# A change to a kernel

A Trainium2 kernel in raw Bass. Each change is traced through the code before it is run; then its result is given, and at the end why.

## The inputs

From the reference program:

~~~python
kernel_name = 'mk_seq_postln_d2_jaxref_r8_9a7290'
~~~

The reference program's inputs, by name, type and shape:

~~~text
L0_attn_hidden_states: float32 [8, 512, 128]
L0_attn_Wq: float32 [128, 1024]
L0_attn_Wk: float32 [128, 1024]
L0_attn_Wv: float32 [128, 1024]
L0_attn_Wo: float32 [1024, 128]
L0_attn_rel_bias_table: float32 [32, 16]
L0_ffn_gate_W: float32 [128, 8]
L0_ffn_gate_b: float32 [8]
L0_ffn_W1: float32 [8, 128, 256]
L0_ffn_b1: float32 [8, 256]
L0_ffn_W2: float32 [8, 256, 128]
L0_ffn_b2: float32 [8, 128]
L0_ffn_ln_gamma: float32 [128]
L0_ffn_ln_beta: float32 [128]
L1_attn_qkv_w: float32 [128, 384]
L1_attn_qkv_b: float32 [384]
L1_attn_qn_scale: float32 [8]
L1_attn_qn_bias: float32 [8]
L1_attn_kn_scale: float32 [8]
L1_attn_kn_bias: float32 [8]
L1_attn_ttt_gate: float32 [128, 512]
L1_attn_ttt_val: float32 [128, 512]
L1_attn_ttt_proj: float32 [512, 128]
L1_attn_proj_w: float32 [128, 128]
L1_attn_proj_b: float32 [128]
L1_ffn_norm_weight: float32 [128]
L1_ffn_router_weight: float32 [16, 128]
L1_ffn_router_bias: float32 [16]
L1_ffn_fc1_weight: float32 [16, 512, 128]
L1_ffn_fc1_bias: float32 [16, 512]
L1_ffn_fc2_weight: float32 [16, 128, 512]
L1_ffn_fc2_bias: float32 [16, 128]
~~~

## The kernel

This version passes the check below. Parts that the changes do not touch are left out, as marked.

~~~python
from contextlib import ExitStack
import math
import numpy as np
import concourse.bass as bass
from concourse import mybir
from concourse.alu_op_type import AluOpType as ALU
F32 = mybir.dt.float32
F32R = mybir.dt.float32r
BF16 = mybir.dt.bfloat16
I32 = mybir.dt.int32
U32 = mybir.dt.uint32
ACT = mybir.ActivationFunctionType
AX = mybir.AxisListType
P = 128
D = 128
BATCH, SEQ = 8, 512
N_TOK = BATCH * SEQ
TILES = N_TOK // P
CHUNKS = N_TOK // 512
HEADS, D_KV = 16, 64
# ... lines 21 to 32 left out
class Core:
# ... lines 34 to 37 left out
    def sem(self, name):
        self.n += 1
        self.semaphores.append(self.nc.alloc_semaphore(f"{name}_{self.n}"))
        return self.semaphores[-1]
# ... lines 42 to 45 left out
    def sb(self, stack, name, shape, dt=F32):
        self.n += 1
        return stack.enter_context(self.nc.sbuf_tensor(f"{name}_{self.n}", shape, dt))
# ... lines 49 to 51 left out
def prepare(core, ins, keep):
    nc = core.nc
    x, ident, wo, bias = (keep[k] for k in ("x", "ident", "wo", "bias"))
# ... lines 55 to 58 left out
    keep["x_in"], keep["bias_in"], keep["wo_in"] = x_in, bias_in, wo_in = tuple(core.sem(n) for n in names)
    with ExitStack() as st:
        whole = [core.sb(st, n, [P, HEADS * D_KV]) for n in ("wq", "wk", "wv")]
        onehot = core.sb(st, "onehot", [BUCKETS, 2 * SEQ])
        table = core.sb(st, "table", [BUCKETS, HEADS])
        line = core.sb(st, "line", [HEADS, 2 * SEQ])
        line_ps = [core.ps(st, f"line_ps{i}", [HEADS, SEQ]) for i in range(2)]
        names = ("b_in", "zeroed", "line_done", "line_copied", "line_out", "w_hi_ready")
        b_in, zeroed, line_done, line_copied, line_out, w_hi_ready = (core.sem(n) for n in names)
        w_in = [core.sem(f"w_in{i}") for i in range(3)]
        block = st.enter_context(nc.Block())
        @block.sync
        def _(sp):
            sp.dma_start(onehot[:, :], ins["relpos_onehot"]).then_inc(b_in, 16)
            sp.dma_start(table[:, :], ins["L0_attn_rel_bias_table"]).then_inc(b_in, 16)
            for i, name in enumerate(("Wq", "Wk", "Wv")):
# ... lines 75 to 79 left out
            for h in range(HEADS):
                src = bass.AP(bias_line.tensor, h * 2 * SEQ, [[1, P], [1, BIAS_W]])
                sp.dma_start(bias[:, h, :], src).then_inc(bias_in, 16)
            for half in range(2):
                sp.dma_start(wo[half * D_KV:(half + 1) * D_KV, :, :], ins["L0_attn_Wo"].rearrange("(h p) d -> p h d", p=D_KV)).then_inc(wo_in, 16)
# ... lines 85 to 110 left out
def transpose_tokens(core, src, dst, ident):
    nc = core.nc
    with ExitStack() as st:
        bank = [core.ps(st, f"tt{i}", [P, 4, P]) for i in range(4)]
        turn_done, by_act, by_dve = core.sem("tt_done"), core.sem("tt_by_act"), core.sem("tt_by_dve")
        block = st.enter_context(nc.Block())
        @block.tensor
        def _(pe):
            for c in range(CHUNKS):
# ... lines 120 to 123 left out
                mm.then_inc(turn_done, 1)
        @block.scalar
        def _(act):
            for c in range(0, CHUNKS, 2):
                act.wait_ge(turn_done, c + 1)
                act.copy(dst[:, c * 512:(c + 1) * 512], bank[c % 4][:, :, :].rearrange("p a b -> p (a b)")).then_inc(by_act, 1)
        @block.vector
        def _(dve):
            for c in range(1, CHUNKS, 2):
                dve.wait_ge(turn_done, c + 1)
                dve.tensor_copy(dst[:, c * 512:(c + 1) * 512], bank[c % 4][:, :, :].rearrange("p a b -> p (a b)")).then_inc(by_dve, 1)
def transpose_parts(core, src, parts, ident):
    nc = core.nc
    hi, lo = parts
    with ExitStack() as st:
        bank = [core.ps(st, f"tp{i}", [P, 4, P]) for i in range(4)]
        turn_done, hi_ready, lo_ready = core.sem("tp_done"), core.sem("tp_hi"), core.sem("tp_lo")
        block = st.enter_context(nc.Block())
        @block.tensor
        def _(pe):
            for c in range(CHUNKS):
# ... lines 145 to 148 left out
                mm.then_inc(turn_done, 1)
        @block.scalar
        def _(act):
            for c in range(CHUNKS):
                act.wait_ge(turn_done, c + 1)
                act.copy(hi[:, c * 512:(c + 1) * 512], flat(bank[c % 4][:, :, :])).then_inc(hi_ready, 1)
        @block.vector
        def _(dve):
            for c in range(CHUNKS):
                dve.wait_ge(hi_ready, c + 1)
                dve.tensor_tensor(lo[:, c * 512:(c + 1) * 512], flat(bank[c % 4][:, :, :]), hi[:, c * 512:(c + 1) * 512].bitcast(F32),
                                  ALU.subtract).then_inc(lo_ready, 1)
PASSES = ((0, 0), (0, 1), (1, 0))
def attention(core, keep):
    nc = core.nc
    x, ident, wo, bias = (keep[k] for k in ("x", "ident", "wo", "bias"))
    wq, wk, wv = keep["wq_parts"], keep["wk_parts"], keep["wv_parts"]
    x_in, bias_in, wo_in = keep["x_in"], keep["bias_in"], keep["wo_in"]
    QT = SEQ // P
    PAIRS = HEADS // 2
    STEPS = PAIRS * BATCH
    GROUP = 4
    GW = GROUP * D_KV
    with ExitStack() as st:
        two = lambda name, shape, dt=F32: [core.sb(st, f"{name}{i}", shape, dt) for i in range(2)]
        rows = core.sb(st, "rows", [P, QT, D])
        xT = two("xT", [P, SEQ], F32R)
        q, k = ([two(f"{n}_{i}", [P, SEQ], F32R) for i in range(2)] for n in "qk")
        prob = [two(f"prob_{i}", [P, QT, SEQ]) for i in range(2)]
# ... lines 178 to 193 stand in the diff
                step(r, 0, r, False)
            with eng.Fori(1, BATCH - 1) as b:
                for r in range(PAIRS):
                    step(PAIRS * b + r, b, r, False)
            for r in range(PAIRS):
                step(STEPS - PAIRS + r, BATCH - 1, r, True)
            for r in range(2):
                step(STEPS + r, BATCH, r, True)
        is_step = lambda s: not isinstance(s, int) or 0 <= s < STEPS
        after = lambda s, n: not isinstance(s, int) or s >= n
# ... lines 204 to 234 stand in the diff
                pe.wait_ge(staged, b + 1)
                for j in range(QT):
                    mm = pe.transpose(misc_ps[0][:, tile_of(j)], rows[:, j, :], ident[:, :])
                mm.then_inc(x_turned, 1)
            def project(to, w, r):
                for n, (u, v) in enumerate(PASSES):
                    mm = pe.matmul(to[:, :], wide(w[u], r), xT[v][:, :], start=(n == 0), stop=(n == 2))
                mm.then_inc(qk_done, 1)
            def make_values(b, n, m):
                group, first = n // 2, n % 2 * 2
                for t in range(2):
                    for i, (u, v) in enumerate(PASSES):
                        mm = pe.matmul(misc_ps[m][:, t * GW:(t + 1) * GW], xT[u][:, tile_of(first + t)], wv[v][:, group * GW:(group + 1) * GW],
                                       start=(i == 0), stop=(i == 2))
                mm.then_inc(val_done, 1)
            def scores(s, p, i):
                if i == 0:
                    pe.wait_ge(qk_lo, 2 * s + 2)
                if after(s, 1) or i >= 1:
                    pe.wait_ge(scored, 8 * s + 2 * i)
                for n, (u, v) in enumerate(PASSES):
                    for a in range(2):
                        mm = pe.matmul(score_ps[a][:, :], q[p][u][head(a), tile_of(i)], k[p][v][head(a), :], start=(n == 0), stop=(n == 2))
                mm.then_inc(score_done, 1)
# ... lines 259 to 265 stand in the diff
                    mm = pe.transpose(turn_ps[g % 2][:, tile_of(t)], prob[p][a][:, t, tile_of(c)], ident[:, :])
                mm.then_inc(turn_done, 1)
            def context(back, r, a):
                if after(back, 1) or a:
                    pe.wait_ge(ctx_ready, 2 * back + a)
                if a == 0 and r % 2 == 0:
                    pe.wait_ge(val_lo, (back - r) + r + 2)
                for c in range(QT):
                    pe.wait_ge(turned_lo, 8 * back + QT * a + c + 1)
                    for n in range(2):
                        mm = pe.matmul(ctx_ps[:, :], val[r // 2 % 2][:, c, r % 2 * 2 + a, :], probT[n][:, c, :],
                                       start=(c == 0 and n == 0), stop=(c == QT - 1 and n == 1))
# ... lines 278 to 288 stand in the diff
                now, turns, sums = is_step(s), after(s, 1) and is_step(back), after(s, 2) and is_step(earlier)
                br = (r - 1) % PAIRS
                if now:
                    scores(s, p, 0)
                if turns:
                    turn(back, 1 - p, 0)
                    turn(back, 1 - p, 1)
                if now:
                    for n, m in value_pairs(r):
                        make_values(b, n, m)
                    if r == PAIRS - 1 and not last:
                        turn_rows(b + 1)
                if sums:
                    add_head(earlier, b if r >= 2 else b - 1, (r - 2) % PAIRS, 1)
                if now:
                    scores(s, p, 1)
                if turns:
                    turn(back, 1 - p, 2)
                    turn(back, 1 - p, 3)
                if now and not (last and r == PAIRS - 1):
                    if r == PAIRS - 1:
                        pe.wait_ge(x_lo, b + 2)
                    elif r == PAIRS - 2:
                        pe.wait_ge(val_lo, PAIRS * b + PAIRS)
                    else:
                        pe.wait_ge(val_lo, PAIRS * b + r + 1)
                    project(misc_ps[1], wq, (r + 1) % PAIRS)
                    project(misc_ps[0], wk, (r + 1) % PAIRS)
                if now:
                    scores(s, p, 2)
                if turns:
# ... lines 320 to 322 left out
                if now:
                    scores(s, p, 3)
                if turns:
                    turn(back, 1 - p, 6)
                    turn(back, 1 - p, 7)
                    if isinstance(s, int) and s == 1:
# ... lines 329 to 332 left out
            pe.wait_ge(x_lo, 1)
# ... lines 334 to 337 left out
        def _(act):
            def copy_rows(b):
                act.wait_ge(x_turned, b + 1)
                act.copy(xT[0][:, :], misc_ps[0][:, :]).then_inc(x_hi, 1)
            def copy_qk(s, p, j):
                act.wait_ge(qk_done, 2 * s + j + 1)
                if j == 0 and after(s, 2):
                    act.wait_ge(score_done, QT * (s - 1))
                act.copy((q, k)[j][p][0][:, :], misc_ps[1 - j][:, :]).then_inc(qk_hi, 1)
            def copy_values(b, n, m):
                group = 4 * b + n // 2
                act.wait_ge(val_done, PAIRS * b + n + 1)
                if after(group, 2):
                    act.wait_ge(ctx_done, 4 * (group - 1))
                first = n % 2 * 2
                act.copy(val[n // 2 % 2][:, first:first + 2, :, 0:D_KV], misc_ps[m][:, :].rearrange("p (t h d) -> p t h d", t=2, h=GROUP)).then_inc(val_hi, 1)
            def turn(back, g):
                act.wait_ge(turn_done, 8 * back + g + 1)
                if g % QT == 0 and (g or after(back, 1)):
                    act.wait_ge(ctx_done, 2 * back + g // QT)
                act.copy(probT[0][:, g % QT, :], turn_ps[g % 2][:, :]).then_inc(turned_hi, 1)
            def copy_context(back, a):
                act.wait_ge(ctx_done, 2 * back + a + 1)
                if after(back, 1):
                    act.wait_ge(sum_done, 2 * back + a - 1)
                act.copy(ctxT[a][:, :], ctx_ps[:, :]).then_inc(ctx_ready, 1)
            def exps(s, p, i, a):
                act.wait_ge(scored, 8 * s + 2 * i + a + 1)
                act.activation(prob[p][a][:, i, :], prob[p][a][:, i, :], ACT.Exp, bias=negmax[p][:, i, a:a + 1], scale=-1.0,
                               accum_out=total[p][:, i, a:a + 1]).then_inc(exp_done, 1)
            def step(s, b, r, last):
                p, back, earlier = r % 2, s - 1, s - 2
                now, turns, sums = is_step(s), after(s, 1) and is_step(back), after(s, 2) and is_step(earlier)
# ... lines 371 to 377 stand in the diff
                            turn(back, 2 * i + a)
                        if now:
                            exps(s, p, i, a)
                    if now and i == 0:
                        for n, m in value_pairs(r):
                            copy_values(b, n, m)
                        if r == PAIRS - 1 and not last:
                            copy_rows(b + 1)
                    if now and i == 1 and not (last and r == PAIRS - 1):
                        copy_qk(s + 1, 1 - p, 0)
                        copy_qk(s + 1, 1 - p, 1)
                if now:
                    exps(s, p, 2, 0)
                    exps(s, p, 2, 1)
                if turns:
                    copy_context(back, 0)
                    turn(back, 4)
                    turn(back, 5)
                for a in range(2):
                    if turns:
                        turn(back, 6 + a)
                    if now:
# ... lines 400 to 405 left out
        def _(dve):
            def rest_of_rows(b):
                dve.wait_ge(x_hi, b + 1)
                dve.tensor_tensor(xT[1][:, :], misc_ps[0][:, :], xT[0][:, :].bitcast(F32), ALU.subtract).then_inc(x_lo, 1)
            def rest_of_qk(s, p, j):
                dve.wait_ge(qk_hi, 2 * s + j + 1)
                t = (q, k)[j][p]
                dve.tensor_tensor(t[1][:, :], misc_ps[1 - j][:, :], t[0][:, :].bitcast(F32), ALU.subtract).then_inc(qk_lo, 1)
            def rest_of_values(b, n, m):
                dve.wait_ge(val_hi, PAIRS * b + n + 1)
                first = n % 2 * 2
                t = val[n // 2 % 2][:, first:first + 2, :, :]
                dve.tensor_tensor(t[:, :, :, D_KV:], misc_ps[m][:, :].rearrange("p (t h d) -> p t h d", t=2, h=GROUP), t[:, :, :, 0:D_KV].bitcast(F32),
                                  ALU.subtract).then_inc(val_lo, 1)
            def score(s, p, i, a, h):
                if a == 0:
                    dve.wait_ge(score_done, QT * s + i + 1)
                    dve.memset(carrier[0:1, i:i + 1], 0.0)
                first = i * P
                dve.tensor_tensor_reduce(prob[p][a][:, i, :], score_ps[a][:, :], bias[:, h, first:first + SEQ][:, ::-1], -1.0, 3.0e38,
                                         ALU.add, ALU.min, negmax[p][:, i, a:a + 1]).then_inc(scored, 1)
# ... lines 427 to 442 stand in the diff
                        score(s, p, i, 1, 2 * r + 1)
                    if turns:
                        rest_of_turn(back, 2 * i)
                        rest_of_turn(back, 2 * i + 1)
                    if i == 0:
                        if now:
                            for n, m in value_pairs(r):
# ... lines 450 to 468 stand in the diff
                if now:
                    score(s, p, 3, 0, 2 * r)
                    score(s, p, 3, 1, 2 * r + 1)
# ... lines 472 to 485 stand in the diff
    ORDER = (0, 1, 3, 2)
    with ExitStack() as st:
        sq = [core.sb(st, f"ln_sq{i}", [P, G, D]) for i in range(2)]
        tot, var = core.sb(st, "ln_tot", [P, TILES]), core.sb(st, "ln_var", [P, TILES])
        std, inv = core.sb(st, "ln_std", [P, TILES]), core.sb(st, "ln_inv", [P, TILES])
        summed, meaned, centred, last_centred, squared, var_ready, var_eps, std_ready, inv_ready, scaled = (core.sem("ln_" + n) for n in (
            "summed", "meaned", "centred", "last_centred", "squared", "var_ready", "var_eps", "std_ready", "inv_ready", "scaled"))
        block = st.enter_context(nc.Block())
        tiles = [slice(g * G, (g + 1) * G) for g in range(GROUPS)]
        wide = lambda v, g: v[:, tiles[g]].unsqueeze(2).to_broadcast([P, G, D])
        @block.vector
        def _(dve):
            for g in range(GROUPS):
                dve.tensor_reduce(tot[:, tiles[g]], src[:, tiles[g], :], AX.X, ALU.add).then_inc(summed, 1)
                dve.wait_ge(summed, g + 1)
                dve.tensor_scalar(tot[:, tiles[g]], tot[:, tiles[g]], 1.0 / D, None, ALU.mult).then_inc(meaned, 1)
            dve.wait_ge(meaned, GROUPS)
            dve.tensor_tensor(dst[:, tiles[3], :], src[:, tiles[3], :], wide(tot, 3), ALU.subtract).then_inc(last_centred, 1)
            for k, g in enumerate(ORDER):
                dve.wait_ge(squared, k + 1)
                dve.tensor_reduce(var[:, tiles[g]], sq[k % 2][:, :, :], AX.X, ALU.add).then_inc(var_ready, 1)
# ... lines 507 to 509 left out
            dve.reciprocal(inv[:, :], std[:, :]).then_inc(inv_ready, 1)
            dve.wait_ge(inv_ready, 1)
            dve.wait_ge(centred, 2)
            for g in (0, 1):
                dve.tensor_tensor(dst[:, tiles[g], :], dst[:, tiles[g], :], wide(inv, g), ALU.mult).then_inc(scaled, 1)
        @block.scalar
        def _(act):
            for k, g in enumerate(ORDER):
# ... lines 518 to 526 left out
            act.wait_ge(inv_ready, 1)
            for t in range(3 * G, 4 * G):
                act.activation(dst[:, t, :], dst[:, t, :], ACT.Copy, scale=inv[:, t:t + 1])
        @block.gpsimd
        def _(pool):
# ... lines 532 to 535 left out
            pool.wait_ge(inv_ready, 1)
            pool.tensor_tensor(dst[:, tiles[2], :], dst[:, tiles[2], :], wide(inv, 2), ALU.mult).then_inc(scaled, 1)
def steps(eng, step, total, lag, peel, period=2):
    for n in range(peel):
        step(n, n % period)
    with eng.Fori(peel // period, total // period) as i:
        for p in range(period):
            step(period * i + p, p)
    for n in range(total, total + lag):
# ... lines 545 to 548 left out
def gates_0(core, ins, keep):
    nc = core.nc
    xT, hot, top = keep["xT"], keep["hot"], keep["top"]
    with ExitStack() as st:
# ... lines 553 to 557 left out
        logits_done, did, exp_done, rank_ready = (core.sem(n) for n in ("logits_done", "did", "exp_done", "rank_ready"))
        block = st.enter_context(nc.Block())
        over = lambda v: v.unsqueeze(2).to_broadcast([P, TILES, E_0])
        along = lambda v: v[:, :].unsqueeze(1).to_broadcast([P, TILES, E_0])
# ... lines 562 to 572 left out
        def _(act):
            act.wait_ge(did, 3)
            act.activation(w[:, :, :], w[:, :, :], ACT.Exp).then_inc(exp_done, 1)
        @block.vector
        def _(dve):
# ... lines 578 to 587 left out
            dve.wait_ge(exp_done, 1)
            then(dve.tensor_reduce(m[:, :], w[:, :, :], AX.X, ALU.add))
            then(dve.reciprocal(r[:, :], m[:, :]))
# ... lines 591 to 603 left out
def places_0(core, keep):
    nc = core.nc
    hot, top, source, weight, expert, home = (keep[k] for k in ("hot", "top", "source", "weight", "expert", "home"))
    R, S, K = 2, SLOT_TILES, SLOT_GROUPS
    with ExitStack() as st:
        ones, before = core.sb(st, "ones", [P, P]), core.sb(st, "before", [P, P])
        token, lane, tile_no = core.sb(st, "token", [P, TILES]), core.sb(st, "lane", [P, P]), core.sb(st, "tile_no", [P, S])
        carry_t, carry_e = core.sb(st, "carry_t", [P, R * E_0, TILES]), core.sb(st, "carry_e", [P, R, E_0])
        total, run, slot = (core.sb(st, n, [P, R * E_0, TILES]) for n in ("total", "run", "slot"))
# ... lines 613 to 621 left out
        ones_ready, const_ready, counted, did, tiled, weighed, turned_back = (core.sem(n) for n in (
# ... lines 623 to 626 left out
        def _(pool):
# ... lines 628 to 639 left out
            for i in range(R):
                pool.wait_ge(tiled, i + 1)
                pool.tensor_tensor(what[i][:, :, 1, :], in_tile[i][:, :, :], top[:, i, :].unsqueeze(2).to_broadcast([P, TILES, S]),
# ... lines 643 to 659 left out
        def _(dve):
# ... lines 661 to 670 left out
            then(dve.tensor_copy(apart(total), by_expert(total_ps)))
            dve.wait_ge(const_ready, CONSTS)
            then(dve.tensor_tensor_scan(flat(run[:, :, :]), flat(carry_t[:, :, :]), flat(total[:, :, :]), 0.0, ALU.mult, ALU.add))
# ... lines 674 to 690 left out
            for i in range(R):
                then(dve.tensor_tensor(in_tile[i][:, :, :], high[:, i, :].unsqueeze(2).to_broadcast([P, TILES, S]),
                                       tile_no[:, :].unsqueeze(1).to_broadcast([P, TILES, S]), ALU.is_equal))
                dve.tensor_tensor(in_lane[i][:, :, :], low[:, i, :].unsqueeze(2).to_broadcast([P, TILES, P]),
                                  lane[:, :].unsqueeze(1).to_broadcast([P, TILES, P]), ALU.is_equal).then_inc(tiled, 1)
# ... lines 696 to 709 left out
def experts_0(core, keep, i):
# ... lines 711 to 714 left out
    IN_W, OUT_W = table.shape[1], result.shape[1]
    G, F, RING = PAIR, H_0 // P, 4
    GROUPS = SLOT_GROUPS
    with ExitStack() as st:
# ... lines 719 to 722 left out
        one, spare = core.sb(st, "one", [P, 1]), core.sb(st, "spare", [P, RING])
# ... lines 724 to 726 left out
        (one_ready, ids_ready, x_turned, x_ready, rest_ready, h_done, hs_ready, h_turned, hT_ready, y_done, y_ready, row_ready) = (core.sem(n) for n in names)
        gathered, sent = [core.sem(f"gathered{j}") for j in range(RING)], [core.sem(f"sent{j}") for j in range(RING)]
# ... lines 729 to 744 left out
        def _(pool):
            pool.memset(one[:, :], 1.0).then_inc(one_ready, 1)
            pool.wait_ge(one_ready, 1)
            if i == 0:
                pool.wait_ge(keep["x_out"], 16)
            def step(n, p):
                if not live(n):
                    return
                if again(n, RING):
                    pool.wait_ge(x_turned, n - RING + 1)
                    pool.wait_ge(rest_ready, n - RING + 1)
                pool.tensor_copy(ids[p][:, :], source[:, i, bass.ds(G * n, G)]).then_inc(ids_ready, 1)
                pool.wait_ge(ids_ready, n + 1)
                pool.tensor_tensor(spare[:, p:p + 1], one[:, :], one[:, :], ALU.mult)
                for g in range(G):
                    pool.indirect_dma_start(out=xg[p][:, g, :], out_offset=None, in_=table,
                                            in_offset=bass.IndirectOffsetOnAxis(ap=ids[p][:, g:g + 1], axis=0)).then_inc(gathered[p], 16)
            run(pool, step)
        @block.tensor
        def _(pe):
            if i == 0:
                pe.wait_ge(keep["w_in"], 96)
            def step(n, p):
                if live(n):
# ... lines 769 to 773 left out
                    mm.then_inc(x_turned, 1)
# ... lines 775 to 806 left out
        def _(act):
            def step(n, p):
                if live(n):
                    act.wait_ge(x_turned, n + 1)
# ... lines 811 to 824 left out
        def _(dve):
            if i == 0:
                dve.wait_ge(keep["w_in"], 96)
            def step(n, p):
                m, q = n - 1, (p - 1) % 2
                if live(m):
# ... lines 831 to 834 left out
                    dve.tensor_tensor(hs[q][:, :, :], h_ps[q][:, :].rearrange("p (g h) -> p g h", g=G),
                                      b1[:, bass.ds(e, 1), :].to_broadcast([P, G, H_0]), ALU.add).then_inc(hs_ready, 1)
                m, q, r = n - 3, (p - 1) % 2, (p - 3) % RING
                if live(m):
# ... lines 839 to 842 left out
                    dve.tensor_tensor(y[q][:, :, :], y_ps[q][:, 0:G * D].rearrange("p (g d) -> p g d", g=G),
                                      b2[:, bass.ds(e, 1), :].to_broadcast([P, G, D]), ALU.add).then_inc(y_ready, 1)
# ... lines 845 to 850 left out
                    for g in range(G):
                        last = dve.scalar_tensor_tensor(row[r][:, g, OUT_W - D:], y[q][:, g, :], weight[:, i, bass.ds(G * m + g, 1)],
                                                        rest[r][:, g, :], ALU.mult, ALU.add)
                    last.then_inc(row_ready, 1)
            run(dve, step)
        @block.sync
        def _(sp):
            def step(n, p):
                m, r = n - 3, (p - 3) % RING
                if live(m):
                    sp.wait_ge(row_ready, m + 1)
                    sp.dma_start(result.rearrange("(j p) w -> p j w", p=P)[:, bass.ds(G * m, G), :], row[r][:, :, :]).then_inc(sent[r], 16)
# ... lines 863 to 865 left out
def finish_0(core, keep, gamma, beta):
    nc = core.nc
    x = keep["x"]
    GROUPS, G = 4, TILES // 4
    with ExitStack() as st:
# ... lines 871 to 873 left out
        mean, var, std, inv = ([core.sb(st, f"{n}{i}", [P, TILES]) for i in range(2)] for n in ("fmean", "fvar", "fstd", "finv"))
        did, finished = core.sem("fdid"), core.sem("finished")
        fetched = [core.sem(f"fetched{g}") for g in range(GROUPS)]
        centred, squared, var_ready, rooted, inv_ready = ([core.sem(f"{n}{i}") for i in range(2)] for n in (
# ... lines 878 to 883 left out
        def _(pool):
            for t in range(TILES):
                pool.indirect_dma_start(out=f[:, t, :], out_offset=None, in_=keep["last_rows"],
                                        in_offset=bass.IndirectOffsetOnAxis(ap=keep["home"][:, t:t + 1], axis=0)).then_inc(fetched[t // G], 16)
        @block.vector
        def _(dve):
# ... lines 890 to 903 left out
            def invert(k, g):
                dve.wait_ge(rooted[k], g + 1)
                dve.reciprocal(inv[k][:, tiles[g]], std[k][:, tiles[g]]).then_inc(inv_ready[k], 1)
            then(dve.tensor_tensor(plus[:, :, :], x[:, :, :], along(beta, TILES), ALU.add))
            for g in range(GROUPS + 1):
# ... lines 909 to 917 left out
                if g < GROUPS:
                    invert(0, g)
                    dve.wait_ge(inv_ready[0], g + 1)
# ... lines 921 to 925 left out
        def _(act):
# ... lines 927 to 934 left out
            for g in range(GROUPS + 1):
# ... lines 936 to 941 left out
                if g >= 1:
                    act.wait_ge(inv_ready[1], g)
                    for t in range((g - 1) * G, g * G):
                        act.activation(x[:, t, :], f[:, t, :], ACT.Copy, scale=inv[1][:, t:t + 1]).then_inc(finished, 1)
# ... lines 946 to 948 left out
def ffn_0(core, ins, keep):
# ... lines 950 to 954 left out
    with ExitStack() as st:
# ... lines 956 to 962 left out
        keep["w_in"], keep["x_out"] = w_in, x_out = core.sem("w_in"), core.sem("x_out")
        keep["gw"], keep["gb"], keep["g_in"] = gw, gb, g_in = core.sb(st, "gw", [P, E_0]), core.sb(st, "gb", [P, E_0]), core.sem("g_in")
# ... lines 965 to 986 left out
TTT_HEADS, HD = 16, 8
# ... lines 988 to 991 left out
def qkv(core, ins, keep):
    nc = core.nc
    xT, qk, v = keep["xT"], keep["qk"], keep["v"]
    GROUPS, G = 8, TILES // 8
    with ExitStack() as st:
# ... lines 997 to 1000 left out
        inv = core.sb(st, "inv", [P, TILES, 2 * TTT_HEADS])
        qk_ps = [core.ps(st, f"qk_ps{i}", [P, SEQ]) for i in range(6)]
        v_ps = [core.ps(st, f"v_ps{i}", [P, SEQ]) for i in range(2)]
        laid, mm_done, biased, squared, summed, rooted, did_a, did_b = (core.sem(n) for n in (
            "laid", "mm_done", "biased", "squared", "summed", "rooted", "did_a", "did_b"))
        eps_done, inv_ready, v_biased = (core.sem(n) for n in ("eps_done", "inv_ready", "v_biased"))
        v_done, v_copied = core.sem("v_done"), core.sem("v_copied")
        block = st.enter_context(nc.Block())
        group = lambda g: slice(g * G, (g + 1) * G)
        def finish(eng, g, did):
            heads = qk[:, group(g), :].rearrange("p t (h d) -> p (t h) d", d=HD)
            wide = lambda v: v[:, group(g), :].rearrange("p t h -> p (t h)").unsqueeze(2).to_broadcast([P, G * 2 * TTT_HEADS, HD])
            eng.wait_ge(inv_ready, g + 1)
            eng.tensor_tensor(heads, heads, wide(inv), ALU.mult).then_inc(did, 1)
            for k, (other, op) in enumerate(((scale, ALU.mult), (shift, ALU.add))):
                eng.wait_ge(did, 3 * (g // 2) + k + 1)
                eng.tensor_tensor(qk[:, group(g), :], qk[:, group(g), :], other[:, :].unsqueeze(1).to_broadcast([P, G, 2 * D]), op).then_inc(did, 1)
# ... lines 1018 to 1030 left out
        def _(dve):
            dve.wait_ge(p_in, 96)
            for g in range(GROUPS + 2):
# ... lines 1034 to 1038 left out
                if k >= 0:
# ... lines 1040 to 1042 left out
                    dve.reciprocal(inv[:, group(k), :], norm[:, group(k), :]).then_inc(inv_ready, 1)
# ... lines 1044 to 1067 left out
        def _(pool):
            pool.wait_ge(p_in, 96)
            for i, wide in enumerate((scale, shift, scale, shift)):
                half = wide[:, (i // 2) * D:(i // 2 + 1) * D].rearrange("p (h d) -> p h d", d=HD)
                pool.tensor_copy(half, small[:, i, :].unsqueeze(1).to_broadcast([P, TTT_HEADS, HD])).then_inc(laid, 1)
            pool.wait_ge(laid, 4)
            for g in range(GROUPS):
                pool.wait_ge(v_copied, g + 1)
                pool.tensor_tensor(v[:, group(g), :], v[:, group(g), :],
                                   b[:, 2 * D:].unsqueeze(1).to_broadcast([P, G, D]), ALU.add).then_inc(v_biased, 1)
# ... lines 1078 to 1081 left out
def ttt_grads(core, keep, grad_ps):
# ... lines 1083 to 1086 left out
    RING = 4
    with ExitStack() as st:
        sb = lambda name, shape: [core.sb(st, f"{name}{i}", shape) for i in range(2)]
        parts = lambda name, shape: [core.sb(st, f"{name}_{half}", shape, F32R) for half in ("hi", "lo")]
# ... lines 1091 to 1100 left out
        (kT_staged, k_staged, u_done, v_done, sg_ready, v_copied, s_ready, h_ready, c_ready, slope_ready, w_ready,
         h_turned, hT_ready, pred_done, dp_ready, dp_turned, dpT_ready, dh_done, du_ready, dv_ready,
         dwp_done, dwg_done, dwv_done, dpT_hi, w_hi, w_lo) = (core.sem(n) for n in names)
# ... lines 1104 to 1108 left out
        def _(pool):
            def step(n, r):
                p = r % 2
                if live(n):
                    if again(n):
                        pool.wait_ge(v_done, n - 1)
                    for k in range(2):
                        pool.tensor_copy(kTs[p][k][:, :], kT[k][:, bass.ds(n * P, P)]).then_inc(kT_staged, 1)
                l = n - 2
                if live(l):
                    if again(l):
                        pool.wait_ge(dwv_done, l - 1)
                    pool.tensor_copy(ks[p][:, :], qk[:, bass.ds(l, 1), D:2 * D].rearrange("p a d -> p (a d)")).then_inc(k_staged, 1)
# ... lines 1122 to 1130 left out
        def _(pe):
# ... lines 1132 to 1136 left out
            def step(n, r):
# ... lines 1138 to 1172 left out
                if live(o):
                    pe.wait_ge(k_staged, o + 1)
                    pe.wait_ge(du_ready, o + 1)
                    pe.matmul(dwg_ps[:, :], ks[q][:, :], du[q][:, :], start=isinstance(o, int) and o == 0,
                              stop=isinstance(o, int) and o == TILES - 1, skip_group_check=True).then_inc(dwg_done, 1)
                    pe.wait_ge(dv_ready, o + 1)
                    pe.matmul(dwv_ps[:, :], ks[q][:, :], dv[q][:, :], start=isinstance(o, int) and o == 0,
                              stop=isinstance(o, int) and o == TILES - 1, skip_group_check=True).then_inc(dwv_done, 1)
            run(pe, step)
        @block.scalar
        def _(act):
            for whole, (hi, _) in trained:
                act.copy(hi[:, :], whole[:, :]).then_inc(w_hi, 1)
# ... lines 1186 to 1209 left out
        def _(dve):
            for k, (whole, (hi, lo)) in enumerate(trained):
                dve.wait_ge(w_hi, k + 1)
                dve.tensor_tensor(lo[:, :], whole[:, :], hi[:, :].bitcast(F32), ALU.subtract).then_inc(w_lo, 1)
# ... lines 1214 to 1247 left out
def newton_schulz(core, keep, grad_ps):
# ... lines 1249 to 1252 left out
    M = 3
    with ExitStack() as st:
# ... lines 1255 to 1257 left out
        part, norm, inv = core.sb(st, "part", [P, M]), core.sb(st, "norm", [P, M]), core.sb(st, "inv", [P, M])
# ... lines 1259 to 1262 left out
        copied, squared, totals, rooted, inv_ready, scaled, turned, x_ready, xT_ready = (core.sem(n) for n in (
            "copied", "squared", "totals", "rooted", "inv_ready", "scaled", "turned", "x_ready", "xT_ready"))
        a_done, a_copied, b_half, aa_done, b_ready, bx_done, bxT_done, updated, const_ready, eps_done = (core.sem(n) for n in (
# ... lines 1266 to 1290 left out
        def _(dve):
# ... lines 1292 to 1295 left out
            dve.reciprocal(inv[:, :], norm[:, :]).then_inc(inv_ready, 1)
            dve.wait_ge(inv_ready, 1)
            dve.wait_ge(squared, M)
            for m in range(M):
                dve.tensor_scalar(first[m], first[m], inv[:, m:m + 1], None, ALU.mult).then_inc(scaled, 1)
# ... lines 1301 to 1324 left out
        def _(pe):
            pe.wait_ge(squared, M)
            pe.matmul(xT_ps[0][:, 0, 0:M], ones[:, :], part[:, :], start=True, stop=True).then_inc(totals, 1)
            for m in range(M):
                pe.wait_ge(scaled, m + 1)
# ... lines 1330 to 1353 left out
def ttt_output(core, ins, keep):
    nc = core.nc
    x, qT, wpT = (keep[k] for k in ("x", "q_parts", "projT"))
    with ExitStack() as st:
        pw, pb = core.sb(st, "proj_w", [P, D]), core.sb(st, "proj_b", [P, D])
        wpp = core.sb(st, "wpp", [P, HC, D])
        wg, wv = ([core.sb(st, f"o{n}_{half}", [P, HID], F32R) for half in ("hi", "lo")] for n in ("wg", "wv"))
        w_hi, w_lo = core.sem("ow_hi"), core.sem("ow_lo")
# ... lines 1362 to 1367 left out
        p_in, fused, fuse_copied, biased, u_done, sg_ready, s_ready, h_ready, o_done, added = (core.sem(n) for n in (
# ... lines 1369 to 1375 left out
        def _(pool):
            pool.wait_ge(p_in, 32)
            pool.tensor_tensor(x[:, :, :], x[:, :, :], pb[:, :].unsqueeze(1).to_broadcast([P, TILES, D]), ALU.add).then_inc(biased, 1)
        @block.tensor
        def _(pe):
# ... lines 1381 to 1395 left out
            def output(k, p):
                pe.wait_ge(h_ready, HC * (k + 1))
                if not isinstance(k, int) or k >= 2:
                    pe.wait_ge(added, k - 1)
# ... lines 1400 to 1490 left out
        turned = [core.sb(st, f"turned_{half}", [P, N_TOK], F32R) for half in ("hi", "lo")]
# ... lines 1492 to 1506 left out
RING = 4
ROW_W = D + E_1
ACC_W = D + 4
def route_1(core, ins, keep):
    nc = core.nc
    x, xT, rows, by_expert, ident = (keep[k] for k in ("x", "xT", "rows", "by_expert", "ident"))
    with ExitStack() as st:
        sq = [core.sb(st, f"rsq{i}", [P, TILES // 4, D]) for i in range(2)]
        ms, inv = core.sb(st, "ms", [P, TILES]), core.sb(st, "rinv", [P, TILES])
# ... lines 1516 to 1518 left out
        with ExitStack() as ph:
            block = ph.enter_context(nc.Block())
            G = TILES // 4
# ... lines 1522 to 1568 left out
        w_in, turned, copied, logits_done, wide_done, wide_ready, spread, did2, exp_done = (core.sem(n) for n in (
# ... lines 1570 to 1618 left out
def choose_1(core, keep):
# ... lines 1620 to 1622 left out
    with ExitStack() as st:
        i32 = lambda name, shape: core.sb(st, name, shape, I32)
        diff, same, before = i32("diff", [P, P]), core.sb(st, "same", [P, P]), core.sb(st, "before", [P, P])
# ... lines 1626 to 1631 left out
        FIRST, START, STEPS = 3, 8, 6
# ... lines 1633 to 1679 left out
        hi, lo = core.sb(st, "hi", [P, SEQ]), core.sb(st, "lo", [P, SEQ])
# ... lines 1681 to 1736 left out
        G = 8
# ... lines 1738 to 1809 left out
def experts_1(core, ins, keep):
# ... lines 1811 to 1813 left out
    with ExitStack() as st:
        sb = lambda name, shape, dt=F32: [core.sb(st, f"{name}{i}", shape, dt) for i in range(2)]
# ... lines 1816 to 1818 left out
        one_col, spare = core.sb(st, "one_col", [P, 1]), core.sb(st, "spare", [P, RING, 2])
# ... lines 1820 to 1990 left out
def combine_1(core, keep):
    nc = core.nc
    x, acc_dram = keep["x"], keep["acc_dram"]
    with ExitStack() as st:
        acc = core.sb(st, "acc", [P, TILES, ACC_W])
        idle, inv = core.sb(st, "idle", [P, TILES]), core.sb(st, "cinv", [P, TILES])
# ... lines 1997 to 2041 left out
    core = Core(nc)
# ... lines 2043 to 2049 left out
            part = lambda name, shape: [core.sb(attn, f"{name}_{half}", shape, F32R) for half in ("hi", "lo")]
            for name in ("wq", "wk", "wv"):
                keep[name + "_parts"] = part(name, [P, HEADS * D_KV])
            keep["wo"] = core.sb(attn, "wo", [P, HEADS, D])
# ... lines 2054 to 2079 left out
~~~

## The check

Each version is built for the chip and then run in the instruction-level simulator with its race detector on. The run must end, and the outputs must be finite and agree with the reference within bounds. A version can fail by a data race, a semaphore race, a deadlock, NaN or inf, wrong values, a read of memory that it has not written, or a refusal by the build. The simulator fills memory that was never written with NaN and refuses most reads of bytes that still belong to an earlier tile.

## Change 1, to the kernel above

~~~diff
--- before.py
+++ after.py
@@ -178,16 +178,18 @@
         probT = two("probT", [P, QT, SEQ], F32R)
         val = two("val", [P, QT, GROUP, 2 * D_KV], F32R)
         ctxT = two("ctxT", [P, SEQ])
-        negmax, total, inv = two("negmax", [P, QT, 2]), two("total", [P, QT, 2]), two("inv", [P, QT, 2])
-        carrier, one, spare = core.sb(st, "carrier", [P, 2 * QT]), core.sb(st, "one", [1, 1]), core.sb(st, "spare", [1, 3 * PAIRS])
+        negmax, total = two("negmax", [P, QT, 2]), two("total", [P, QT, 2])
+        inv = [core.sb(st, f"inv{i}", [P, QT, 2]) for i in range(4)]
+        scaled = two("scaled", [P, QT, D])
+        carrier, one, spare = core.sb(st, "carrier", [P, 2 * QT]), core.sb(st, "one", [1, 1]), core.sb(st, "spare", [1, 2 * PAIRS])
         bank = lambda name: core.ps(st, name, [P, SEQ])
         score_ps, turn_ps = [bank("score_ps0"), bank("score_ps1")], [bank("turn_ps0"), bank("turn_ps1")]
         misc_ps = [bank("misc_ps0"), bank("misc_ps1")]
         ctx_ps, out_ps = bank("ctx_ps"), bank("out_ps")
-        names = ("score_done", "scored", "exp_done", "inv_ready", "prob_ready", "turn_done", "turned_hi", "turned_lo", "ctx_done", "ctx_ready",
-                 "val_done", "val_hi", "val_lo", "qk_done", "qk_hi", "qk_lo", "staged", "x_turned", "x_hi", "x_lo", "sum_done", "added", "one_ready")
-        (score_done, scored, exp_done, inv_ready, prob_ready, turn_done, turned_hi, turned_lo, ctx_done, ctx_ready,
-         val_done, val_hi, val_lo, qk_done, qk_hi, qk_lo, staged, x_turned, x_hi, x_lo, sum_done, added, one_ready) = (core.sem(n) for n in names)
+        names = ("score_done", "scored", "exp_done", "inv_ready", "turn_done", "turned_hi", "turned_lo", "ctx_done", "ctx_ready",
+                 "val_done", "val_hi", "val_lo", "qk_done", "qk_hi", "qk_lo", "staged", "x_turned", "x_hi", "x_lo", "sum_done", "scaled_ready", "added", "one_ready")
+        (score_done, scored, exp_done, inv_ready, turn_done, turned_hi, turned_lo, ctx_done, ctx_ready,
+         val_done, val_hi, val_lo, qk_done, qk_hi, qk_lo, staged, x_turned, x_hi, x_lo, sum_done, scaled_ready, added, one_ready) = (core.sem(n) for n in names)
         block = st.enter_context(nc.Block())
         def steps_of(eng, step):
             for r in range(PAIRS):
@@ -204,31 +206,32 @@
         head = lambda a: slice(a * D_KV, (a + 1) * D_KV)
         tile_of = lambda i: slice(i * P, (i + 1) * P)
         wide = lambda w, r: w[:, r * P:(r + 1) * P]
-        CUTS = ((0, 2), (2, 3), (3, 4))
         def value_pairs(r):
             return ((r, 0),) if r < 6 else ((6, 0), (7, 1)) if r == 6 else ()
         @block.gpsimd
         def _(pool):
             def stage(b):
                 pool.tensor_copy(rows[:, :, :], x[:, bass.ds(b * QT, QT), :] if not isinstance(b, int) else x[:, b * QT:(b + 1) * QT, :]).then_inc(staged, 1)
+            def add(back, b, r, a):
+                pool.wait_ge(scaled_ready, 2 * back + a + 1)
+                pool.tensor_tensor(spare[:, 2 * r + a:2 * r + a + 1], one[:, :], one[:, :], ALU.mult)
+                mine = x[:, b * QT:(b + 1) * QT, :] if isinstance(b, int) else x[:, bass.ds(b * QT, QT), :]
+                pool.tensor_tensor(mine, mine, scaled[a][:, :, :], ALU.add).then_inc(added, 1)
             def step(s, b, r, last):
-                if not is_step(s):
-                    return
-                p = r % 2
-                if r == 3 and not last:
+                back, earlier = s - 1, s - 2
+                if after(s, 2) and is_step(earlier):
+                    add(earlier, b if r >= 2 else b - 1, (r - 2) % PAIRS, 1)
+                if after(s, 1) and is_step(back):
+                    add(back, b if r >= 1 else b - 1, (r - 1) % PAIRS, 0)
+                if r == 3 and not last and is_step(s):
                     pool.wait_ge(x_turned, b + 1)
                     stage(b + 1)
-                for n, (lo, hi) in enumerate(CUTS):
-                    pool.wait_ge(inv_ready, 3 * s + n + 1)
-                    pool.tensor_tensor(spare[:, 3 * r + n:3 * r + n + 1], one[:, :], one[:, :], ALU.mult)
-                    for i in range(lo, hi):
-                        for a in range(2):
-                            pool.tensor_scalar(prob[p][a][:, i, :], prob[p][a][:, i, :], inv[p][:, i, a:a + 1], None, ALU.mult).then_inc(prob_ready, 1)
             pool.memset(one[:, :], 1.0).then_inc(one_ready, 1)
             pool.wait_ge(x_in, 16)
             stage(0)
             pool.wait_ge(one_ready, 1)
             steps_of(pool, step)
+            pool.wait_ge(added, HEADS * BATCH)
         @block.tensor
         def _(pe):
             def turn_rows(b):
@@ -259,7 +262,7 @@
             def turn(back, p, g):
                 a, c = g // QT, g % QT
                 if c == 0:
-                    pe.wait_ge(prob_ready, 8 * back + 7 + a)
+                    pe.wait_ge(exp_done, 8 * back + 7 + a)
                 if after(back, 1) or g >= 2:
                     pe.wait_ge(turned_lo, 8 * back + g - 1)
                 for t in range(QT):
@@ -278,11 +281,10 @@
                 mm.then_inc(ctx_done, 1)
             def add_head(back, b, r, a):
                 pe.wait_ge(ctx_ready, 2 * back + a + 1)
-                if r == 0 and a == 0 and after(b, 1):
-                    pe.wait_ge(added, b)
+                if after(back, 1) or a:
+                    pe.wait_ge(scaled_ready, 2 * back + a)
                 for t in range(QT):
-                    mm = pe.matmul(out_ps[:, tile_of(t)], ctxT[a][:, tile_of(t)], wo[:, 2 * r + a, :],
-                                   start=(r == 0 and a == 0 and t == 0), stop=(r == PAIRS - 1 and a == 1), skip_group_check=True)
+                    mm = pe.matmul(out_ps[:, tile_of(t)], ctxT[a][:, tile_of(t)], wo[:, 2 * r + a, :], start=True, stop=True)
                 mm.then_inc(sum_done, 1)
             def step(s, b, r, last):
                 p, back, earlier = r % 2, s - 1, s - 2
@@ -371,7 +373,7 @@
                 if sums:
                     copy_context(earlier, 1)
                 if now and after(s, 2):
-                    act.wait_ge(inv_ready, 3 * (s - 1))
+                    act.wait_ge(inv_ready, s - 1)
                 for i in range(2):
                     for a in range(2):
                         if turns:
@@ -427,16 +429,21 @@
             def rest_of_turn(back, g):
                 dve.wait_ge(turned_hi, 8 * back + g + 1)
                 dve.tensor_tensor(probT[1][:, g % QT, :], turn_ps[g % 2][:, :], probT[0][:, g % QT, :].bitcast(F32), ALU.subtract).then_inc(turned_lo, 1)
-            def invert(s, p, n):
-                lo, hi = CUTS[n]
-                dve.wait_ge(exp_done, 8 * s + 2 * hi)
-                dve.reciprocal(inv[p][:, lo:hi, :], total[p][:, lo:hi, :]).then_inc(inv_ready, 1)
+            def invert(back, r):
+                dve.wait_ge(exp_done, 8 * back + 8)
+                dve.reciprocal(inv[r % 4][:, :, :], total[r % 2][:, :, :]).then_inc(inv_ready, 1)
+            def scale_head(back, r, a):
+                dve.wait_ge(sum_done, 2 * back + a + 1)
+                dve.wait_ge(inv_ready, back + 1)
+                if after(back, 1):
+                    dve.wait_ge(added, 2 * back + a - 1)
+                dve.tensor_tensor(scaled[a][:, :, :], out_ps[:, :].rearrange("p (t d) -> p t d", t=QT),
+                                  inv[r % 4][:, :, a:a + 1].to_broadcast([P, QT, D]), ALU.mult).then_inc(scaled_ready, 1)
             def step(s, b, r, last):
-                p, back = r % 2, s - 1
-                now, turns = is_step(s), after(s, 1) and is_step(back)
+                p, back, earlier = r % 2, s - 1, s - 2
+                now, turns, sums = is_step(s), after(s, 1) and is_step(back), after(s, 2) and is_step(earlier)
                 if now and after(s, 2):
                     dve.wait_ge(turn_done, 8 * (s - 1))
-                    dve.wait_ge(prob_ready, 8 * (s - 1))
                 for i in range(2):
                     if now:
                         score(s, p, i, 0, 2 * r)
@@ -450,19 +457,17 @@
                                 rest_of_values(b, n, m)
                             if r == PAIRS - 1 and not last:
                                 rest_of_rows(b + 1)
-                        if r == 1 and after(b, 1):
-                            dve.wait_ge(sum_done, HEADS * b)
-                            mine = x[:, (b - 1) * QT:b * QT, :] if isinstance(b, int) else x[:, bass.ds((b - 1) * QT, QT), :]
-                            dve.tensor_tensor(mine, mine, out_ps[:, :].rearrange("p (t d) -> p t d", t=QT), ALU.add).then_inc(added, 1)
+                        if turns:
+                            invert(back, (r - 1) % PAIRS)
+                        if sums:
+                            scale_head(earlier, (r - 2) % PAIRS, 1)
                 if now:
-                    invert(s, p, 0)
                     if not (last and r == PAIRS - 1):
                         rest_of_qk(s + 1, 1 - p, 0)
                     score(s, p, 2, 0, 2 * r)
                     score(s, p, 2, 1, 2 * r + 1)
                     if not (last and r == PAIRS - 1):
                         rest_of_qk(s + 1, 1 - p, 1)
-                    invert(s, p, 1)
                 if turns:
                     rest_of_turn(back, 4)
                     rest_of_turn(back, 5)
@@ -472,14 +477,12 @@
                 if turns:
                     rest_of_turn(back, 6)
                     rest_of_turn(back, 7)
-                if now:
-                    invert(s, p, 2)
+                    scale_head(back, (r - 1) % PAIRS, 0)
             rest_of_rows(0)
             rest_of_qk(0, 0, 0)
             rest_of_qk(0, 0, 1)
             dve.wait_ge(bias_in, 16 * HEADS)
             steps_of(dve, step)
-            dve.wait_ge(added, BATCH)
 def layernorm(core, src, dst):
     nc = core.nc
     GROUPS, G = 4, TILES // 4
~~~

### Trace

1. Hunks in order.
   - Allocation: `inv` grows from two to four tiles of `[P, QT, 2]`; new `scaled`, two of `[P, QT, D]`; `spare` shrinks to `[1, 2 * PAIRS]`; `prob_ready` goes and `scaled_ready` comes.
   - Pool: the scaling of `prob` goes; `add` into `x` comes, counted by `added`.
   - PE `turn`: waits on `exp_done`.
   - PE `add_head`: `start=True, stop=True` per head, guarded by `scaled_ready`.
   - ACT: `inv_ready` threshold is `s - 1`.
   - DVE: one `invert` per step, new `scale_head` from `out_ps`, the `prob_ready` wait goes, and the per-batch add into `x` goes.
   - DVE end: the `added` wait moves to Pool.

2. Space. `scaled` adds 4096 bytes per partition and `inv` 64, while `spare` loses 32. The printed attention tiles (`rows` 2 KiB, `xT` 4, `q`/`k` 16, `prob` 32, `probT` 16, `val` 16, `ctxT` 4, `scaled` 4) come to 94 KiB. What `keep` holds is partly left out, so no total can be formed. PSUM stays at eight banks.

3. Does `turn` read `prob` before ACT finishes it? ACT issues exps in the order (0,0), (0,1) … (3,0), (3,1), each adding 1 to `exp_done`. `pe.wait_ge(exp_done, 8 * back + 7 + a)` with back=0, a=0 needs 7, which includes (3,0). With a=1 it needs 8. Only ACT increments it. The unscaled probabilities are therefore complete.

4. Is `prob[p]` overwritten too early once `prob_ready` is gone? At s=2 DVE waits `turn_done >= 8`, all turns of step 0, which in turn follow its exps. No Pool access to `prob` remains. At s=63 the threshold is 496, the turns of steps 0..61. Closed by `dve.wait_ge(turn_done, 8 * (s - 1))`.

5. `total` and `inv`. `invert(back, ...)` waits `exp_done >= 8 * back + 8`, then writes `inv[r % 4]`. ACT reuses `total[p]` at s=2 after `inv_ready >= 1`, the invert of step 0. `inv` of step 0 is read by scale 0 at the end of step 1 and by scale 1 in step 2, then rewritten in step 5. The same-engine read is guarded by `dve.wait_ge(inv_ready, back + 1)`. Since PAIRS is 8, `r % 4` equals `back % 4` across batches. These counts agree.

6. `out_ps`. Number the heads n = 2*back + a. PE head n waits `scaled_ready >= n`, so scale n-1 has read the bank. DVE scale n waits `sum_done >= n + 1`. Four `start=True` matmuls write disjoint columns; the Trainium skill's PSUM page says that `first_mm` clears bits, not data, so earlier columns survive. Writer and reader of the bank alternate. One PSUM input and one SBUF input are legal for VectorE.

7. Values. Row (t, partition) of `out_ps` is query t*128+partition, and `inv[:, t, a]` is that query's reciprocal sum. Scaling after the linear projection is the same mathematics. The per-head outputs sum into `x` in fp32, 16 adds per batch. No wrong factor is found.

8. Deadlock? Head 0 of `back` is scaled at the end of DVE's step. Its PE call lies in omitted lines; the printed call for head 1 comes after `scores(s, p, 0)` and two turns. DVE's order there is score 0, two turns, values, `invert`, `scale_head`, which matches PE's order before `scores(s, p, 1)`. ACT's `copy_context(earlier, 1)` waits `sum_done >= 2*earlier`, which head 0 of that step alone satisfies. Scale n waits only for `added >= n - 1`, the adds through n-2. No cycle shows.

9. Indices of `add`. At s=1: back=0, r index 0, batch 0. At r=0 in the loop both adds go to `b - 1`, with head-pair indices 6 and 7. At STEPS+0 both go to batch 7; at STEPS+1 only the a=1 add goes. That makes 128 adds, equal to `HEADS * BATCH`. `spare` index reaches 2*7+1 = 15, inside 16 columns.

10. `scaled[a]` reuse: scale n overwrites what add n-2 read and waits `added >= 2 * back + a - 1` = n-1, so adds 0..n-2 are finished. That covers `scaled`.

11. `x` itself: is add n-1 complete when add n reads the same `mine`? Both touch `x[:, b*QT:(b+1)*QT, :]` and add n reads what n-1 wrote. Take n=1: Pool waits `scaled_ready >= 2`. Scale 1 (back=0, a=1) has `after(0, 1)` false, so it waits for no `added`. Scale 1 needs `sum_done >= 2`, and head 1 on PE needs `scaled_ready >= 1`, which is scale 0 only. Add 0 appears nowhere in that chain. For n=2, scale 2 waits `added >= 1`, which is add 0 and not add 1. A middle case, n=65, waits `added >= 64`, adds 0..63 and not 64. The last, n=127, waits 126, adds 0..125 and not 126.

12. Does anything else order the pair? Between them Pool issues only the `spare` multiply, with no wait on `added`; the one Pool wait on `added` stands after all steps. The programming model asks for same-engine waits often. The Trainium skill's GPSIMD page says that consecutive Pool instructions are no barrier between cores, yet a core begins the next one after its own share, and here each partition stays on one core. On silicon this pair may therefore be harmless. The passing code nevertheless waits between dependent Pool instructions: `pool.memset(one...)` then `pool.wait_ge(one_ready, 1)`, and in `finish` `eng.wait_ge(did, ...)` between in-place steps. A detector that counts semaphore order alone would flag add n-1's write against add n's read and write. Whether Pool program order satisfies it is not settled by the printed lines.

13. Staging against adds: `stage(b + 1)` reads another batch's rows of `x`. Adds to batch b follow `stage(b)` through `staged`, the projections and `scaled_ready`. Closed.

14. Forecast. The counts for `out_ps`, `scaled`, `inv`, `total` and `prob` all close. The one dependence with no semaphore is the repeated in-place add into `x` on Pool, short by exactly one count on every trip from the first. A data race on `x` is the likelier outcome; the main alternative is a pass, should same-core Pool order count.

Verdict before the run: it fails with a data race (chance of passing: 42 in 100).

### Result

The version failed with a data race.

~~~text
RaceCondition: Single-core race (core 0)
READ(x_1) without proper synchronization with prior op WRITE(x_1) which is Pool instruction #12, but this READ is only synchronized with Pool instructions through #9.
Prior Instruction I-135 :  PL TensorTensor out=[dt.float32@x_1_set:[[4096, 128], [1, 512]]] in=[dt.float32@x_1_set:[[4096, 128], [1, 512]], dt.float32@scaled0_60_set:[[512, 128], [1, 512]]] op=AluOpType.add  update:S[added_94]++1
Current Instruction I-138 :  PL TensorTensor out=[dt.float32@x_1_set:[[4096, 128], [1, 512]]] in=[dt.float32@x_1_set:[[4096, 128], [1, 512]], dt.float32@scaled1_61_set:[[512, 128], [1, 512]]] op=AluOpType.add  update:S[added_94]++1
~~~

## Trying a fix

Step 11 found this fault. I-135 is add 0 and I-138 is add 1: both Pool adds in place on the same rows of x_1. The READ belongs to I-138, ordered only through #9, short of WRITE #12. Pool must wait for `added` at `2 * back + a` before each add except the first.

~~~diff
--- before.py
+++ after.py
@@ -215,4 +215,6 @@
             def add(back, b, r, a):
                 pool.wait_ge(scaled_ready, 2 * back + a + 1)
+                if after(back, 1) or a:
+                    pool.wait_ge(added, 2 * back + a)
                 pool.tensor_tensor(spare[:, 2 * r + a:2 * r + a + 1], one[:, :], one[:, :], ALU.mult)
                 mine = x[:, b * QT:(b + 1) * QT, :] if isinstance(b, int) else x[:, bass.ds(b * QT, QT), :]
~~~

Add n = 2 * back + a now waits for adds 0 to n-1, whose increments come from Pool instructions earlier in its own queue, so no cycle is formed. The wait covers the read and the write of `x`, within a batch and across batches. No space is added. The remaining risk is a second fault later in the loop, since the first run stopped at the second add; the traced counts for `out_ps`, `scaled` and `inv` close. Chance of passing: 88 in 100.

The patched version passed the check.

The pass confirms that the missing wait was the only fault the check saw; the patched version was not run on a chip. The patch cures it and keeps the whole change. It orders a little more than needed: at a batch start, such as n = 16, add n-1 touched other rows of `x`, and its wait also holds back the `spare` multiply. The same count in `scale_head` would serve, but would hold DVE's scaling behind the previous add.

## Why change 1 failed

The deciding rule comes from the message: Pool issue order does not count as synchronization for a read after a write. A wait or an explicit drain must prove the earlier write complete, and the waits that guard `scaled` prove it only for the add two back.

In the starting kernel a single DVE add per batch touched these rows, so no such chain existed.

On a chip it is unclear. Both operands start at partition 0, so each partition keeps its core, and the Trainium skill's GPSIMD warning concerns a different core's writes.

The trace in hindsight. Step 11 decided it, with the right counts for n = 1, 2, 65 and 127; the result settles the doubt of steps 12 and 14 over Pool program order.

Step 8, "which head 0 of that step alone satisfies", is false: `sum_done >= 2*earlier` is met once heads 0 to 2*earlier-1 are done, so the second head of the step before meets it.

Step 11, "add n reads what n-1 wrote", fails at batch starts such as n = 16; 8 × 15 = 120 pairs depend. Step 14's "on every trip from the first" fails at the same batch starts.

Step 12, "Pool issues only the `spare` multiply", is false at `r == 3` outside the last batch, where the `x_turned` wait and `stage(b + 1)` also stand between two adds.

Left-out lines carried the end of step 3's exp order, part of step 8, and which engines run step 12's `finish`.

To carry over. When a change turns one add per batch into repeated in-place adds on Pool, count whether each add waits for the add just before it. A wait that protects the source buffer two adds back leaves the accumulator one count short.
